# A change to a kernel

A Trainium2 kernel in raw Bass. Each change is traced through the code before it is run; then its result is given, and at the end why.

## The inputs

From the reference program:

~~~python
kernel_name = 'mk_flamingo_gated_d4_seqx_r8_4bab1d'
~~~

The reference program's inputs, by name, type and shape:

~~~text
x: float32 [16, 128, 128]
ctx_1024: float32 [16, 128, 128]
itok_SxS2_0_2016: int32 [128, 128]
g_xattn: float32 [4]
g_ffn: float32 [4]
L0_xattn_Wg: float32 [128, 8]
L0_xattn_bg: float32 [8]
L0_xattn_W1: float32 [8, 128, 512]
L0_xattn_b1: float32 [8, 512]
L0_xattn_W2: float32 [8, 512, 128]
L0_xattn_b2: float32 [8, 128]
L0_ffn_w1: float32 [512, 128]
L0_ffn_b1: float32 [512]
L0_ffn_w2: float32 [128, 512]
L0_ffn_b2: float32 [128]
L1_xattn_Wq: float32 [128, 128]
L1_xattn_Wk: float32 [128, 128]
L1_xattn_Wv: float32 [128, 128]
L1_xattn_Wo: float32 [128, 128]
L1_ffn_sel_w: float32 [1024, 128]
L1_ffn_sel_b: float32 [1024]
L1_ffn_comp_w: float32 [8, 128, 128]
L1_ffn_comp_b: float32 [8, 128]
L2_xattn_igate_w: float32 [8, 384]
L2_xattn_igate_b: float32 [8]
L2_xattn_fgate_w: float32 [8, 384]
L2_xattn_fgate_b: float32 [8]
L2_xattn_rpe: float32 [2017, 128]
L2_xattn_ln_w: float32 [128]
L2_xattn_ln_b: float32 [128]
L2_ffn_router_w: float32 [8, 128]
L2_ffn_w1: float32 [8, 128, 512]
L2_ffn_b1: float32 [8, 512]
L2_ffn_w2: float32 [8, 512, 128]
L2_ffn_b2: float32 [8, 128]
L3_xattn_Wq: float32 [128, 128]
L3_xattn_Wk: float32 [128, 128]
L3_xattn_Wv: float32 [128, 128]
L3_xattn_gru_wi: float32 [384, 128]
L3_xattn_gru_wh: float32 [384, 128]
L3_xattn_gru_bi: float32 [384]
L3_xattn_gru_bh: float32 [384]
L3_xattn_slot_norm_w: float32 [128]
L3_xattn_input_norm_w: float32 [128]
L3_ffn_W1: float32 [512, 128]
L3_ffn_b1: float32 [512]
L3_ffn_W2: float32 [128, 512]
L3_ffn_b2: float32 [128]
~~~

## The kernel

This version passes the check below. Parts that the changes do not touch are left out, as marked.

~~~python
import concourse.bass as bass
from concourse import mybir
from contextlib import ExitStack
B, S, D = 16, 128, 128
T = B * S
CW = 512
NCH = T // CW
BC = CW // S
E, F = 8, 512
FT = F // 128
NH1, HD1 = 16, D // 16
BLK, NBLK = 64, S // 64
NC = 8
NH2, HD2 = 8, D // 8
HALF = B // 2
CAP = int(S * 2.0 / E) + 1
ITERS = 3
LAYERS = 8
# ... lines 19 to 23 left out
COL_AT = {}
# ... lines 25 to 27 left out
def flamingo_kernel(nc, ins, out, stop=LAYERS):
    f32, bf16, f16, f8, i32 = (mybir.dt.float32, mybir.dt.bfloat16, mybir.dt.float16,
                               mybir.dt.float8e4, mybir.dt.int32)
    ALU, ACT, AX = mybir.AluOpType, mybir.ActivationFunctionType, mybir.AxisListType.X
    ADD, SUB, MUL, MAX, MIN = ALU.add, ALU.subtract, ALU.mult, ALU.max, ALU.min
    with ExitStack() as ctx:
        def sb(name, shape, dt=f32):
            return ctx.enter_context(nc.sbuf_tensor(name, shape, dt))
        def sem(name):
            return ctx.enter_context(nc.semaphore(name))
        xT = sb("xT", [D, T])
        nT = sb("nT", [D, T])
        cT = sb("cT", [D, T])
        big = sb("big", [128, 20480])
        wA = big[:, 0:2 * E * F]
# ... lines 43 to 53 stand in the diff
        idx = sb("idx", [128, S], i32)
        vx = sb("vx", [S, B * NH2 * (HD2 + 1)])
        y4 = sb("y4", [128, CW])
        small = sb("small", [128, 2048])
        identb = sb("identb", [128, 128], bf16)
        maskb = sb("maskb", [128, S], bf16)
        hm16b = sb("hm16b", [128, NH1], bf16)
        gkv = sb("gkv", [128, B * 2 * NH2])
        ones = sb("ones", [128, 128])
        eps5 = sb("eps5", [128, 1])
        eps6 = sb("eps6", [128, 1])
        one1 = sb("one1", [128, 1])
        gt = sb("gt", [128, LAYERS])
# ... lines 67 to 69 left out
        ps = ctx.enter_context(nc.psum_tensor("ps", [128, 8 * 512], f32))
        def bank(n, w=512):
            return ps[:, 512 * n:512 * n + w]
        def col(name, j=0):
            at = COL_AT[name][0] + j
            return wcols[:, at:at + 1]
        ident = consts[:, 0:128]
        tri = consts[:, 128:256]
        mean_w = consts[:, 256:384]
        maskneg = consts[:, 384:512]
        centre_w = consts[:, 512:640]
        hm16 = consts[:, 640:640 + NH1]
        hm8 = consts[:, 640 + NH1:640 + NH1 + NH2]
# ... lines 83 to 88 stand in the diff
        gru_w = wA[:, 3 * D:9 * D]
        l3f_w = wA[:, 9 * D:9 * D + 2 * F]
        tern = wA[:, 9 * D + 2 * F:9 * D + 3 * F].bitcast(f16)
        def cs(c):
            return slice(c * CW, (c + 1) * CW)
        def tok(b):
            return slice(b * S, (b + 1) * S)
        LOADS = {"const": 1, "cols": 3, "gate": 1, "ctx": 2, "l0f": 2, "l1x": 1, "l1f": 1, "l2x": 1, "l2f": 1, "l3": 3}
        LOADS.update({"x0": 1, "x1": 1})
        LOADS.update({"experts%d" % j: 8 if stop > 5 else 4 for j in range(E // 2)})
# ... lines 99 to 104 left out
        s_x = sem("x_updated")
        s_cen = sem("ln_centred")
# ... lines 107 to 109 left out
        s_norm = sem("ln_normed")
# ... lines 111 to 115 left out
        def loaded(eng, k, n=None):
            eng.wait_ge(s_load[k], 16 * (n or LOADS[k]))
        block = ctx.enter_context(nc.Block())
        class Chain:
            def __init__(self, eng, s):
                self.eng, self.s, self.n = eng, s, 0
            def __call__(self, ins):
                self.n += 1
                ins.then_inc(self.s, 1)
                self.eng.wait_ge(self.s, self.n)
        def sems(layer, names):
            return {k: sem(layer + "_" + k) for k in names.split()}
# ... lines 128 to 134 stand in the diff
        M5 = sems("moe5", "logit exp_in exp score scT_ps sel sel_ps ntok_ps ntok onehot gval xg_ps xg xg_lo gT_ps gT "
                  "up act down y ytok_ps ytok out_ps")
        X6 = sems("slot", "csq pn side_ps side sq var rstd s_ps ein e attn "
                  "u_ps rinv u rz_ps g_ps rz t n slots")
        F7 = sems("ffn7", "sum thr tern up act lo lo_pool down")
        ORDER = [("cen", 0), ("cen", 1), ("var", 0), ("cen", 2), ("var", 1), ("cen", 3), ("var", 2), ("var", 3)]
        CEN = (4, 0, 0, 0, 4, 0, 3, 0)
        VAR = (2, 4, 6, 6, 0, 6, 0, 4)
        SPLIT = (0, 7)
        def pe_norm(te, i):
            if i == 0:
                loaded(te, "const")
            if i == 4:
                te.wait_ge(F3["best"], NC * NCH // 2)
                te.wait_ge(F3["cand"], NC * NCH // 2)
                te.wait_ge(X4["peT_act"], PG)
            for part, c in ORDER:
                n = NCH * i + c
                if part == "cen":
                    if i == 0:
                        loaded(te, "x1" if c else "x0")
                    else:
                        te.wait_ge(s_x, NCH * (i - 1) + c + 1)
                    te.matmul(bank(CEN[i] + c), centre_w, xT[:, cs(c)], start=True, stop=True).then_inc(s_cen, 1)
                else:
# ... lines 160 to 162 left out
                    te.matmul(bank(VAR[i] + c % 2), mean_w, nT[:, cs(c)], start=True, stop=True).then_inc(s_var, 1)
            te.wait_ge(s_norm, NCH * (i + 1))
        def act_norm(act, link, i):
            if i == 0:
                act.wait_ge(s_set, 4)
            for part, c in ORDER:
                n = NCH * i + c
                if part == "cen":
                    act.wait_ge(s_cen, n + 1)
                    act.activation(nT[:, cs(c)], bank(CEN[i] + c), ACT.Square).then_inc(s_sq, 1)
                else:
                    act.wait_ge(s_var, n + 1)
                    link(act.activation(nT[:, cs(c)], bank(VAR[i] + c % 2), ACT.Ln, bias=eps5[:]))
                    act.activation(nT[:, cs(c)], nT[:, cs(c)], ACT.Exp, scale=-0.5).then_inc(s_rstd, 1)
        def dve_norm(dve, i):
            for c in range(NCH):
                n = NCH * i + c
                dve.wait_ge(s_rstd, n + 1)
                dve.tensor_tensor(nT[:, cs(c)], bank(CEN[i] + c), nT[:, cs(c)], MUL).then_inc(s_norm, 1)
                if i in SPLIT:
                    m = NCH * SPLIT.index(i) + c
                    dve.wait_ge(s_norm, n + 1)
                    dve.tensor_copy(x16[:, c, 0, :], nT[:, cs(c)]).then_inc(s_hi, 1)
                    dve.wait_ge(s_hi, m + 1)
                    dve.tensor_tensor(x16[:, c, 1, :], nT[:, cs(c)], x16[:, c, 0, :], SUB).then_inc(s_lo, 1)
        W_UP = 64.0
# ... lines 189 to 193 left out
        PARTS = ((0, 0), (1, 0), (0, 1))
# ... lines 195 to 197 left out
        def sm(at, n=B * E):
            return small[:, at:at + n]
# ... lines 200 to 211 left out
        def dve_w_lo(dve, e):
            dve.wait_ge(M0["w_hi"], e + 1)
            dve.scalar_tensor_tensor(w16[:, e, 1, :], stage[:, e % 4, :], W_UP, w16[:, e, 0, :], MUL, SUB).then_inc(M0["w16"], 1)
# ... lines 215 to 220 left out
        def act_w_hi(act, e):
            loaded(act, "experts%d" % (e // 2), 4)
            act.activation(w16[:, e, 0, :], stage[:, e % 4, :], ACT.Copy, scale=W_UP).then_inc(M0["w_hi"], 1)
# ... lines 224 to 265 left out
        def pe_moe_out(te, c):
# ... lines 267 to 271 left out
            for t in range(BC):
                dst = bank(6)[:, t * S:(t + 1) * S]
# ... lines 274 to 276 left out
        def act_moe(act):
            act.wait_ge(M0["w_hi"], 1)
            act_w_hi(act, 1)
            for k in range(NCH * E):
                for f in range(FT):
# ... lines 282 to 288 left out
                    act.activation(h16[:, k % 2, 0, f, :], bank(f), ACT.Relu, bias=b, scale=1 / W_UP).then_inc(M0["act"], 1)
                if k + 2 < E:
                    act_w_hi(act, k + 2)
                if k == 0:
                    act.wait_ge(M0["exp_in"], 1)
                    act.activation(ex, ex, ACT.Exp).then_inc(M0["exp"], 1)
                if k % E == E // 2 + 1:
                    act.wait_ge(M0["combT_ps"], k // E + 1)
                    act.activation(combT[:, cs(k // E)], ps[0:E, 3584:4096], ACT.Copy).then_inc(M0["combT"], 1)
        def dve_moe_lo(dve, k):
            for f in range(FT):
                dve.wait_ge(M0["act"], FT * k + f + 1)
                dve.tensor_tensor(h16[:, k % 2, 1, f, :], h32[:, f, :], h16[:, k % 2, 0, f, :], SUB).then_inc(M0["lo"], 1)
        def dve_moe(dve):
            for k in range(NCH * E):
# ... lines 304 to 311 left out
                for t in range(BC):
                    y = bank(4 + k % 2)[:, t * D:(t + 1) * D]
                    w = comb_dn[:, c * BC + t, e:e + 1]
                    if e == 0:
                        ins_ = dve.tensor_scalar(acc[:, t, :], y, w, None, MUL)
                    else:
                        ins_ = dve.scalar_tensor_tensor(acc[:, t, :], y, w, acc[:, t, :], MUL, ADD)
                ins_.then_inc(M0["acc"], 1)
# ... lines 320 to 323 left out
        def dve_moe_out(dve, c):
            dve.wait_ge(M0["out_ps"], c + 1)
            dve.scalar_tensor_tensor(xT[:, cs(c)], bank(6), gt[:, 0:1], xT[:, cs(c)], MUL, ADD).then_inc(s_x, 1)
# ... lines 327 to 332 left out
        def dve_layer0(dve, link):
            loaded(dve, "cols")
            loaded(dve, "gate")
            dve.tensor_tensor(ctx_w[:, E:], gate_w[:, 2 * NH2:4 * NH2], gate_w[:, 4 * NH2:6 * NH2], ADD).then_inc(X4["ctx_w"], 1)
# ... lines 337 to 345 left out
            dve.tensor_tensor(gkv[:].rearrange("p (b g) -> p b g", b=B), ctx_ps[:, :, E:], gb, ADD).then_inc(X4["gkv"], 1)
            link(dve.tensor_reduce(red, lg, AX, MAX))
            dve.tensor_tensor(ex, lg, per_b(red), SUB).then_inc(M0["exp_in"], 1)
# ... lines 349 to 358 left out
            dve.wait_ge(M0["exp"], 1)
# ... lines 360 to 367 left out
        w2q = small[:, 0:FT * D // 4].bitcast(f8).rearrange("p (t d) -> p t d", t=FT)
        hq = work[:, 0:2 * FT * CW // 4].bitcast(f8).rearrange("p (r t n) -> p r t n", r=2, t=FT)
        o16 = work[:, 2048:2048 + CW].bitcast(f16).rearrange("p (r n) -> p r n", r=2)
        def pe_layer1(te):
            pe_norm(te, 1)
            loaded(te, "l0f")
            for c in range(NCH + 1):
                if c < NCH:
                    for f in range(FT):
                        if c:
# ... lines 378 to 383 stand in the diff
                    te.wait_ge(F1["act"], FT * (k + 1))
                    if k >= 2:
                        te.wait_ge(F1["o16"], k - 1)
                    for f in range(FT):
                        mm = te.matmul(bank(4 + k % 2), w2q[:, f, :], hq[:, k % 2, f, :],
                                       start=(f == 0), stop=(f == FT - 1))
                    mm.then_inc(F1["down"], 1)
        def act_layer1(act, link):
            act_norm(act, link, 1)
            loaded(act, "l0f")
            act.activation(w2q, l0f_w2.rearrange("p (t d) -> p t d", t=FT), ACT.Copy,
                           saturate=False).then_inc(F1["w2q"], 1)
            link(act.activation(bq16[:], col("l0f_b2"), ACT.Copy))
            link(act.activation(bq[:], bq16[:], ACT.Copy))
            for c in range(NCH + 1):
                if c < NCH:
                    for f in range(FT):
                        act.wait_ge(F1["up"], FT * c + f + 1)
                        if c >= 2:
# ... lines 403 to 408 stand in the diff
                    if k >= 2:
                        act.wait_ge(s_x, NCH + k - 1)
                    act.activation(o16[:, k % 2, :], bank(4 + k % 2), ACT.Identity, bias=bq[:]).then_inc(F1["o16"], 1)
# ... lines 412 to 615 stand in the diff
        best = work[:, 4096:4096 + CW2]
        take = work[:, 5120:5120 + 2 * CW2].bitcast(i32).rearrange("p (r n) -> p r n", r=2)
        def pe_layer3(te):
            pe_norm(te, 3)
            loaded(te, "l1f")
            for k in range(NC * NCH // 2):
                n = NC - 1 - k % NC
                for w, first_bank, done in ((n, 0, "sel"), (NC + n, 4, "comp")):
                    if done == "sel" and k >= 2:
# ... lines 625 to 627 left out
                    at = first_bank + (2 * (k % 2) if done == "sel" else 0)
# ... lines 629 to 635 left out
        def act_layer3(act, link):
            act_norm(act, link, 3)
            for k in range(NC * NCH // 2):
# ... lines 639 to 641 left out
                dst = val[:, k // NC, :] if k % NC == 0 else cand[:, k % 2, :]
                act.activation(dst, ps[:, 2048:2048 + CW2], ACT.Identity,
                               bias=col("l1f_comp_b", NC - 1 - k % NC)).then_inc(F3["cand"], 1)
                for r in range(2):
                    act.wait_ge(X4["peT_ps"], 2 * k + r + 1)
                    act.activation(*turned(k, r), ACT.Copy).then_inc(X4["peT_act"], 1)
        def dve_layer3(dve, link):
            dve_norm(dve, 3)
            for k in range(NC * NCH // 2):
# ... lines 651 to 656 left out
                if k % NC == 0:
                    dve.tensor_scalar(best, sel, b, None, ADD).then_inc(F3["best"], 1)
                    continue
                dve.scalar_tensor_tensor(take[:, k % 2, :], sel, b, best, ADD, ALU.is_ge).then_inc(F3["take"], 1)
                dve.scalar_tensor_tensor(best, sel, b, best, ADD, MAX).then_inc(F3["best"], 1)
# ... lines 662 to 664 left out
                if k % NC == NC - 1:
                    dve.wait_ge(F3["picked"], picks(k))
                    for r in range(2):
                        c = 2 * (k // NC) + r
                        dve.scalar_tensor_tensor(xT[:, cs(c)], v[:, r * CW:(r + 1) * CW], gt[:, 3:4], xT[:, cs(c)], MUL, ADD).then_inc(s_x, 1)
# ... lines 670 to 678 left out
        qblk = big[:, 0:B * S * NH2].rearrange("p (b v h) -> p b v h", b=B, v=S)
# ... lines 680 to 692 left out
        PER_STEP = 2
        IN_L0 = PER_STEP * NCH * E
        qhalf = big[:, 0:QR * NH2 // 2 * S].rearrange("p (r j v) -> p r j v", r=QR, j=NH2 // 2)
        def pool_gather(pool, v0, v1):
            for v in range(v0, v1):
                if v:
                    pool.wait_ge(s_gather, 16 * v)
                pool.indirect_dma_start(out=pe[:, v * D:(v + 1) * D], out_offset=None, in_=ins["rpe"],
                                        in_offset=bass.IndirectOffsetOnAxis(ap=idx[:, v:v + 1], axis=0)).then_inc(s_gather, 16)
        def pool_layer4(pool, link):
            pool.wait_ge(s_x, NCH)
            pool.memset(vx4[:, :, :, HD2:HW2], 1.0).then_inc(X4["ones"], 1)
        def pool_queries(pool):
            pool.wait_ge(s_norm, NCH * 5)
            for h in QBLK_POOL:
                pool.tensor_scalar(qblk[:, :, :, h].rearrange("p b v -> p (b v)"), nT[:], hm8[:, h:h + 1],
                                   None, MUL).then_inc(X4["qblk"], 1)
# ... lines 710 to 729 left out
        def pe_layer4(te):
# ... lines 731 to 758 left out
            for st in range(B + 4):
                if st < B:
# ... lines 761 to 764 left out
                    for j in range(2):
                        half = slice(64 * j, 64 * j + 64)
# ... lines 767 to 795 left out
        def act_layer4(act, link):
            act_norm(act, link, 4)
            act.wait_ge(s_norm, NCH * 5)
            for h in QBLK_ACT:
                act.activation(qblk[:, :, :, h].rearrange("p b v -> p (b v)"), nT[:], ACT.Copy,
                               scale=hm8[:, h:h + 1]).then_inc(X4["qblk"], 1)
# ... lines 802 to 809 left out
            for st in range(B + 4):
                if st < B:
                    if st >= 2:
                        act.wait_ge(X4["c"], st - 1)
                    for j in range(2):
                        act.wait_ge(X4["d_ps"], 2 * st + j + 1)
                        for h in range(4 * j, 4 * j + 4):
                            g = st * NH2 + h
                            ins_ = act.activation(dx[:, st % 2, h, :], bank(4 + j)[:, (h % 4) * S:(h % 4 + 1) * S], ACT.Exp,
# ... lines 819 to 830 left out
        def dve_layer4(dve, link):
# ... lines 832 to 843 left out
            for f in range(0, PG, 2):
# ... lines 845 to 851 left out
                if f == AT_CM - 4:
# ... lines 853 to 857 left out
                    for t in range(3):
                        src = crest if t else ncm
# ... lines 860 to 862 left out
                if f in (AT_CM + 2, AT_CM + 4, AT_CM + 6):
                    t = (f - AT_CM) // 2 - 1
                    ins_ = dve.tensor_tensor(cmblk[:, t, :, :], cmp3[:, t, :].unsqueeze(1).to_broadcast([128, NH2, S]),
# ... lines 866 to 874 left out
            for st in range(B + 4):
# ... lines 876 to 889 left out
                wide = [128, BC, NH2, HD2]
# ... lines 891 to 931 left out
        XG_END = 9 * D + 2 * F + E * EW
# ... lines 933 to 938 left out
        def parts5(e, j):
            at = big[:, XG_END + j * F:XG_END + (j + 1) * F] if e == 0 else loaded5(e - 1, j)
# ... lines 941 to 945 left out
        def pe_context(te, n0, n1):
            for n in range(n0, n1):
# ... lines 948 to 952 left out
                dst = bank(6 + n % 2)
# ... lines 954 to 966 left out
        def act_context(act, link, n0, n1):
            for n in range(n0, n1):
                stage, c = n // NCH, n % NCH
                act.wait_ge(X6["side_ps"], n + 1)
                src = bank(6 + n % 2)
                if stage == 0:
                    link(act.activation(kq[:, cs(c)], src, ACT.Ln, bias=eps6[:]))
                    ins_ = act.activation(kq[:, cs(c)], kq[:, cs(c)], ACT.Exp, scale=-0.5)
                elif stage == 1:
                    ins_ = act.activation(kq[:, cs(c)], src, ACT.Copy, scale=D ** -0.5)
                elif stage == 2:
                    ins_ = act.activation(kq[:, cs(c)], src, ACT.Copy, scale=col("slot_w"))
# ... lines 979 to 1079 left out
        def act_layer5(act, link):
# ... lines 1081 to 1094 left out
            for u in range(FT * E):
# ... lines 1096 to 1101 left out
                for dst in (h32_5[:, u % 3, :], h16_5[:, e % 2, 0, f, :]):
                    ins_ = act.activation(dst.rearrange("p (r n) -> p r n", r=2), pair(u % 3), ACT.Gelu,
# ... lines 1104 to 1112 left out
        def dve_gval(dve, c):
            wide = [128, BC * E, CAP]
# ... lines 1115 to 1118 left out
        def dve_layer5(dve, link):
# ... lines 1120 to 1123 left out
            dve.tensor_tensor(ex, pl, per_b(red), SUB).then_inc(M5["exp_in"], 1)
# ... lines 1125 to 1131 left out
            src, dst = scT, pick_a
            for r in range(CAP // 8):
                link(dve.max(top8, src))
                link(dve.match_replace(dst, top8, src, -1.0))
                src, dst = dst, (pick_b if dst is pick_a else pick_a)
            for r in range(CAP % 8):
# ... lines 1138 to 1140 left out
                src, dst = dst, src
# ... lines 1142 to 1146 left out
            wide = [128, BC * E, CAP]
# ... lines 1148 to 1163 left out
            for e in range(E + 1):
# ... lines 1165 to 1169 left out
                if e:
                    dve.wait_ge(M5["down"], e)
                    for r in range(2):
                        ins_ = dve.tensor_scalar(yT5[:, r * HALF:(r + 1) * HALF, e - 1, :],
# ... lines 1174 to 1298 left out
        def pool_layer7(pool, link):
            pool.wait_ge(F7["thr"], 2)
            for j in range(2):
# ... lines 1302 to 1304 left out
                ins_ = pool.tensor_tensor(t, w, t, SUB)
# ... lines 1306 to 1335 left out
        def act_layer7(act, link):
            act_norm(act, link, 7)
            for c in range(NCH):
                for f in range(FT):
# ... lines 1340 to 1344 left out
                    ins_ = act.activation(h32[:, f, :], bank(f), ACT.Gelu, bias=col("l3f_b1", f))
                    if f < FT // 2:
                        ins_ = act.activation(h16[:, c % 2, 0, f, :], bank(f), ACT.Gelu, bias=col("l3f_b1", f))
# ... lines 1348 to 1363 left out
        def _(sp):
            def load(k, dst, name, at=0):
                sp.dma_start(dst, ins[name][:, at:at + dst.shape[-1]]).then_inc(s_load[k], 16)
# ... lines 1367 to 1387 left out
            sp.wait_ge(s_x, NCH)
            load("l1f", l1f_w[:], "l1f_w")
            sp.dma_start(vx4[:, :, :, 0:HD2], ins["ctok"]).then_inc(s_load["l2x"], 16)
# ... lines 1391 to 1401 left out
            for c in range(NCH):
                sp.wait_ge(s_x, NCH * (stop - 1) + c + 1)
                sp.dma_start(out[:, cs(c)], xT[:, cs(c)]).then_inc(s_out, 16)
            sp.wait_ge(s_out, 16 * NCH)
        @block.gpsimd
        def _(pool):
# ... lines 1408 to 1424 left out
        def _(te):
# ... lines 1426 to 1428 left out
        def _(act):
            link = Chain(act, s_act)
            loaded(act, "cols")
            act.activation(gt[:], rows[:, 0:LAYERS], ACT.Tanh).then_inc(s_g, 1)
            act.preload_act_table_set(LN_EXP)
            act.activation(identb[:], ident, ACT.Copy).then_inc(s_g, 1)
            act.activation(maskb[:], maskneg, ACT.Copy).then_inc(s_g, 1)
            act.activation(hm16b[:], hm16, ACT.Copy).then_inc(s_g, 1)
# ... lines 1437 to 1439 left out
        def _(dve):
# ... lines 1441 to 1443 left out
def lay_out(i):
    import numpy as np
    a = {k: np.asarray(v) for k, v in i.items()}
    def two(x):
        return x.reshape(x.shape[0], -1)
# ... lines 1449 to 1452 left out
    cols = {"l0x_b1": tiles(a["L0_xattn_b1"]), "l0f_b1": tiles(a["L0_ffn_b1"]), "l0f_b2": a["L0_ffn_b2"][:, None],
            "l1f_sel_b": a["L1_ffn_sel_b"].reshape(D, NC), "l1f_comp_b": a["L1_ffn_comp_b"].T,
            "ln_w": a["L2_xattn_ln_w"][:, None], "ln_b": a["L2_xattn_ln_b"][:, None],
            "l2f_b1": tiles(a["L2_ffn_b1"]), "l2f_b2": a["L2_ffn_b2"].T, "gru_bi": tiles(a["L3_xattn_gru_bi"]), "gru_bh": tiles(a["L3_xattn_gru_bh"]),
            "slot_w": a["L3_xattn_slot_norm_w"][:, None], "input_w": a["L3_xattn_input_norm_w"][:, None],
            "l3f_b1": tiles(a["L3_ffn_b1"]), "l3f_b2": a["L3_ffn_b2"][:, None]}
    p = np.arange(128)
    consts = np.concatenate([
        np.eye(128), p[:, None] <= p[None, :], np.full((128, 128), 1.0 / D),
# ... lines 1462 to 1474 stand in the diff
        "idxT": a["itok_SxS2_0_2016"].T, "rpe": a["L2_xattn_rpe"],
        "wcols": cat([cols[n] for n, _ in COLS], axis=1), "consts": consts.astype(np.float32),
        "rows": np.broadcast_to(row, (128, row.size)),
# ... lines 1478 to 1484 stand in the diff
        "l3x_w": cat([a["L3_xattn_Wq"], a["L3_xattn_Wk"].T, a["L3_xattn_Wv"].T], axis=1),
        "gru_w": cat([a["L3_xattn_gru_wi"].T, a["L3_xattn_gru_wh"].T], axis=1),
        "l3f_w": cat([a["L3_ffn_W1"].T, two(a["L3_ffn_W2"].T.reshape(FT, 128, D).transpose(1, 0, 2))], axis=1),
    }
    return {k: np.ascontiguousarray(v) for k, v in arrays.items()}
def build(nc, arrays, stop=LAYERS):
    ins = {k: nc.dram_tensor("in_" + k, list(v.shape), mybir.dt.from_np(v.dtype), kind="ExternalInput").ap()
           for k, v in arrays.items()}
    out = nc.dram_tensor("out_xT", [D, T], mybir.dt.float32, kind="ExternalOutput").ap()
# ... lines 1494 to 1503 left out
~~~

## The check

Each version is built for the chip and then run in the instruction-level simulator with its race detector on. The run must end, and the outputs must be finite and agree with the reference within bounds. A version can fail by a data race, a semaphore race, a deadlock, NaN or inf, wrong values, a read of memory that it has not written, or a refusal by the build. The simulator fills memory that was never written with NaN and refuses most reads of bytes that still belong to an earlier tile.

## Change 1, to the kernel above

~~~diff
--- before.py
+++ after.py
@@ -43,11 +43,11 @@
         work = big[:, 2 * E * F:20480]
         pe = sb("pe", [128, S * D])
         wcols = sb("wcols", [128, NCOL])
-        consts = sb("consts", [128, 5 * 128 + NH1 + 2 * NH2 + CAP + NH2 // 2])
+        consts = sb("consts", [128, 5 * 128 + NH1 + 2 * NH2 + CAP + NH2 // 2 + 170])
         rows = sb("rows", [128, LAYERS + E + 2 * NH2])
         ctx_w = sb("ctx_w", [D, E + 2 * NH2])
         l0x_b2 = sb("l0x_b2", [E, D])
-        l1x_w = sb("l1x_w", [D, 4 * D])
+        l1x_w = sb("l1x_w", [D, 7 * D])
         l1f_w = sb("l1f_w", [D, 2 * NC * D])
         gate_w = sb("gate_w", [D, 3 * 2 * NH2])
         l2f_wr = sb("l2f_wr", [D, E])
@@ -83,6 +83,12 @@
         every8 = consts[:, 640 + NH1 + NH2:640 + NH1 + 2 * NH2]
         places = consts[:, 640 + NH1 + 2 * NH2:640 + NH1 + 2 * NH2 + CAP]
         hm4 = consts[:, 640 + NH1 + 2 * NH2 + CAP:640 + NH1 + 2 * NH2 + CAP + NH2 // 2]
+        at2 = 640 + NH1 + 2 * NH2 + CAP + NH2 // 2
+        head4 = consts[:, at2:at2 + 4]
+        minus4 = consts[:, at2 + 4:at2 + 8]
+        of_half = consts[:, at2 + 8:at2 + 10]
+        to_keys = consts[:, at2 + 10:at2 + 138]
+        sum_w = consts[:, at2 + 138:at2 + 170]
         l0f_w1 = work[:, 11264:11264 + F]
         l0f_w2 = work[:, 11776:11776 + F]
         l3x_w = wA[:, 0:3 * D]
@@ -128,7 +134,7 @@
         MOE = "w_hi w16 logit exp_in exp comb combT_ps combT up act lo down acc out_ps"
         M0 = sems("moe0", MOE)
         F1 = sems("ffn1", "w2q up act down o16")
-        A2 = sems("attn2", "vset k_ps v_ps k low v kblk s exp_in exp fill filled pv o")
+        A2 = sems("attn2", "proj_ps hi low v kblk qblk s mx mT mblk st exp pv on y_ps")
         F3 = sems("ffn3", "sel comp take best cand picked")
         X4 = sems("mlstm", "ctx_w gkv peT_ps peT_act gate_ps absf lnf logf csum_ps aT_ps a cm "
                   "cmT_ps mld emx ones qblk qhalf khop_ps khop_act khop_dve cmblk qk d_ps d c h_ps h vin rs hn ht_ps y")
@@ -378,6 +384,7 @@
                             te.wait_ge(F1["act"], FT * (c - 1) + f + 1)
                         te.matmul(bank(f), l0f_w1[:, f * 128:(f + 1) * 128], nT[:, cs(c)],
                                   start=True, stop=True).then_inc(F1["up"], 1)
+                    pe_keys(te, c)
                 if c:
                     k = c - 1
                     te.wait_ge(F1["w2q"], 1)
@@ -403,6 +410,8 @@
                             act.wait_ge(F1["down"], c - 1)
                         act.activation(hq[:, c % 2, f, :], bank(f), ACT.Relu, bias=col("l0f_b1", f),
                                        saturate=False).then_inc(F1["act"], 1)
+                    act.wait_ge(A2["proj_ps"], 2 * c + 1)
+                    act.activation(kT[:, 0, cs(c)], bank(6), ACT.Copy).then_inc(A2["hi"], 1)
                 if c:
                     k = c - 1
                     act.wait_ge(F1["down"], k + 1)
@@ -412,204 +421,222 @@
         def dve_layer1(dve, link):
             dve_norm(dve, 1)
             for c in range(NCH + 1):
+                if c < NCH:
+                    dve_keys(dve, c)
                 if c:
                     k = c - 1
                     dve.wait_ge(F1["o16"], c)
                     dve.scalar_tensor_tensor(xT[:, cs(k)], o16[:, k % 2, :], gt[:, 1:2], xT[:, cs(k)], MUL, ADD).then_inc(s_x, 1)
-        WEIGHT1 = 2.0
-        VW = 2 * (HD1 + 1)
-        vext = wA[:, 0:B * NH1 * VW].rearrange("p (b h w) -> p b h w", b=B, h=NH1)
-        kT = wA[:, B * NH1 * VW:B * NH1 * VW + T].bitcast(f16).rearrange("p (r n) -> p r n", r=2)
+        vext = wA[:, 0:B * NH1 * 2 * HD1].rearrange("p (b h w) -> p b h w", b=B, h=NH1)
+        kT = wA[:, B * NH1 * 2 * HD1:B * NH1 * 2 * HD1 + T].bitcast(f16).rearrange("p (r n) -> p r n", r=2)
         qT = nT[:].bitcast(f16).rearrange("p (c r n) -> p c r n", c=NCH, r=2)
-        kblk = work[:, 0:4096].bitcast(f16).rearrange("p (s r h k) -> p s r h k", s=2, r=2, h=NH1)
+        KS, QS = 3, 2
+        qblk1 = work[:, 0:1024].bitcast(f16).rearrange("p (s r j q) -> p s r j q", s=QS, r=2, j=4)
+        mblk = work[:, 1024:2048].rearrange("p (s j q) -> p s j q", s=2, j=4)
+        kblk = work[:, 2560:4096].bitcast(f16).rearrange("p (s r j k) -> p s r j k", s=KS, r=2, j=4)
+        pr = work[:, 4096:8192].rearrange("p (s t j q) -> p s t j q", s=2, t=4, j=4)
+        on = work[:, 8192:12288].rearrange("p (s j b q) -> p s j b q", s=2, j=4, b=BC)
+        mxp = sm(0, 256).rearrange("p (s t w) -> p s t w", s=2, t=4)
+        rsum = sm(512, 512)
         Q_SCALE = HD1 ** -0.5
-        pr = work[:, 4096:8192].rearrange("p (r h k) -> p r h k", r=2, h=NH1)
-        prT = work[:, 8192:12288].rearrange("p (r h q) -> p r h q", r=2, h=NH1)
-        mx = sm(0, NH1 * NBLK // 2)
-        rs = sm(32, NH1 * NBLK)
-        o_a = sm(64, 128).rearrange("p (h w) -> p h w", h=NH1)
-        o_b = sm(192, 128).rearrange("p (h w) -> p h w", h=NH1)
-        otok = sm(512, 512).rearrange("p (b d) -> p b d", b=BC)
-        oT = sm(1024, 512)
-        y2 = sm(1536, 512)
-        HH = NH1 // 2
-        STEPS = 2 * B
-        CS = 2 * BC
-        TURNS = []
-        for _t in range(STEPS + 5):
-            if _t == 0 or _t < STEPS - 1 and _t % CS == CS - 1:
-                TURNS.append((_t, ("q", (_t + 1) // CS)))
-            if 2 <= _t < STEPS + 2:
-                TURNS += [(_t, ("t", _t - 2, j)) for j in range(2)]
-            if _t >= CS + 3 and (_t - 3) % CS == 0:
-                TURNS.append((_t, ("o", (_t - 3) // CS - 1)))
-            if _t >= CS + 4 and (_t - 4) % CS == 0:
-                TURNS.append((_t, ("y", (_t - 4) // CS - 1)))
-        def fill_at(*what):
-            return [w for _, w in TURNS].index(what) + 1
+        def quad(t):
+            return slice(32 * t, 32 * t + 32)
+        def pe_keys(te, c):
+            if c == 0:
+                loaded(te, "l1x")
+            else:
+                te.wait_ge(A2["low"], c)
+                te.wait_ge(A2["v"], c)
+            te.matmul(bank(6), l1x_w[:, D:2 * D], cT[:, cs(c)], start=True, stop=True).then_inc(A2["proj_ps"], 1)
+            for t in range(BC):
+                mm = te.matmul(bank(7)[:, t * D:(t + 1) * D], cT[:, tok(c * BC + t)], l1x_w[:, 2 * D:3 * D], start=True, stop=True)
+            mm.then_inc(A2["proj_ps"], 1)
+        def dve_keys(dve, c):
+            dve.wait_ge(A2["hi"], c + 1)
+            dve.tensor_tensor(kT[:, 1, cs(c)], bank(6), kT[:, 0, cs(c)], SUB).then_inc(A2["low"], 1)
+            dve.wait_ge(A2["proj_ps"], 2 * c + 2)
+            wide = [128, BC * NH1, 2, HD1]
+            dve.tensor_tensor(vext[:, c * BC:(c + 1) * BC, :, :].rearrange("p b h (g w) -> p (b h) g w", g=2),
+                              bank(7).rearrange("p (n w) -> p n w", w=HD1).unsqueeze(2).to_broadcast(wide),
+                              of_half.unsqueeze(1).unsqueeze(3).to_broadcast(wide), MUL).then_inc(A2["v"], 1)
+        def pe_queries(te, c):
+            te.matmul(bank(1), l1x_w[:, 0:D], nT[:, cs(c)], start=True, stop=True).then_inc(A2["proj_ps"], 1)
+        def pe_scores(te, b, t, part):
+            p, r = PARTS[part]
+            return te.matmul(bank(t), qT[quad(t), b // BC, p, b % BC * S:(b % BC + 1) * S], kblk[quad(t), b % KS, r, :, :],
+                             start=(part == 0), stop=(part == 2))
+        def pe_turned(te, b, t, part):
+            if part == 3:
+                return te.matmul(bank(4 + t % 2), to_keys[quad(t), :], mblk[quad(t), b % 2, :, :], start=False, stop=True)
+            p, r = PARTS[part]
+            return te.matmul(bank(4 + t % 2), kT[quad(t), p, tok(b)], qblk1[quad(t), b % QS, r, :, :],
+                             start=(part == 0), stop=False)
+        def pe_maxima(te, b):
+            te.wait_ge(A2["mx"], 2 * b + 2)
+            te.transpose(bank(2)[:, 0:128], mxp[:, b % 2, :, :].rearrange("p t w -> p (t w)"), ident).then_inc(A2["mT"], 1)
+        def pe_values(te, b):
+            te.wait_ge(A2["exp"], 2 * b + 2)
+            if b:
+                te.wait_ge(A2["on"], b)
+            for j in range(4):
+                for t in range(4):
+                    te.matmul(bank(6)[32 * t:32 * t + 2 * HD1, j * S:(j + 1) * S], vext[:, b, 4 * t + j, :], pr[:, b % 2, t, j, :],
+                              start=True, stop=True)
+            for t in range(4):
+                mm = te.matmul(bank(7)[quad(t), :], sum_w, pr[:, b % 2, t, :, :], start=True, stop=True)
+            mm.then_inc(A2["pv"], 1)
+        def pe_project(te, c):
+            te.wait_ge(A2["on"], BC * (c + 1))
+            for j in range(4):
+                mm = te.matmul(bank(0), l1x_w[:, (3 + j) * D:(4 + j) * D], on[:, c % 2, j, :, :], start=(j == 0), stop=(j == 3))
+            mm.then_inc(A2["y_ps"], 1)
         def pe_layer2(te):
+            te.wait_ge(A2["low"], NCH)
+            te.wait_ge(A2["v"], NCH)
             pe_norm(te, 2)
-            loaded(te, "l1x")
-            for c in range(NCH):
-                te.matmul(bank(c), l1x_w[:, D:2 * D], cT[:, cs(c)], start=True, stop=True).then_inc(A2["k_ps"], 1)
+            pe_queries(te, 0)
+            te.wait_ge(A2["low"], NCH + 1)
+            te.wait_ge(A2["v"], NCH)
+            te.wait_ge(A2["kblk"], 1)
+            for u in range(2):
+                for part in range(3):
+                    for t in (2 * u, 2 * u + 1):
+                        mm = pe_scores(te, 0, t, part)
+                mm.then_inc(A2["s"], 1)
+            te.wait_ge(A2["kblk"], 2)
+            te.wait_ge(A2["mx"], 1)
+            for part in range(3):
+                for t in (0, 1):
+                    mm = pe_scores(te, 1, t, part)
+            mm.then_inc(A2["s"], 1)
+            pe_maxima(te, 0)
+            for b in range(B + 2):
+                if b + 2 < B and (b + 2) % BC == 0:
+                    te.wait_ge(A2["mx"], 2 * b + 3)
+                    pe_queries(te, (b + 2) // BC)
+                if b >= BC + 1 and (b - BC - 1) % BC == 0:
+                    if b + 1 < B:
+                        te.wait_ge(A2["mx"], 2 * b + 3)
+                    pe_project(te, (b - BC - 1) // BC)
+                if b < B:
+                    te.wait_ge(A2["mblk"], b + 1)
+                    te.wait_ge(A2["qblk"], b + 1)
+                    if b:
+                        te.wait_ge(A2["exp"], 2 * b)
+                    for part in range(4):
+                        for t in (0, 1):
+                            mm = pe_turned(te, b, t, part)
+                        if part == 3:
+                            mm.then_inc(A2["st"], 1)
+                        elif b + 1 < B:
+                            for t in (2, 3):
+                                mm = pe_scores(te, b + 1, t, part)
+                            if part == 2:
+                                mm.then_inc(A2["s"], 1)
+                if 1 <= b <= B:
+                    pe_values(te, b - 1)
+                if b + 1 < B:
+                    pe_maxima(te, b + 1)
+                if b < B:
+                    te.wait_ge(A2["exp"], 2 * b + 1)
+                    if b + 2 < B:
+                        te.wait_ge(A2["kblk"], b + 3)
+                        te.wait_ge(A2["mx"], 2 * b + 3)
+                        if (b + 2) % BC == 0:
+                            te.wait_ge(A2["low"], NCH + (b + 2) // BC + 1)
+                        if b >= BC + 1 and (b - BC - 1) % BC == 0:
+                            te.wait_ge(s_x, 2 * NCH + (b - BC - 1) // BC + 1)
+                    for part in range(4):
+                        for t in (2, 3):
+                            mm = pe_turned(te, b, t, part)
+                        if part == 3:
+                            mm.then_inc(A2["st"], 1)
+                        elif b + 2 < B:
+                            for t in (0, 1):
+                                mm = pe_scores(te, b + 2, t, part)
+                            if part == 2:
+                                mm.then_inc(A2["s"], 1)
+        def pool_spread(pool, dst, src):
+            wide = [128, 2, 4, S]
+            return pool.tensor_tensor(dst, src.unsqueeze(2).to_broadcast(wide),
+                                      head4.unsqueeze(1).unsqueeze(3).to_broadcast(wide), MUL)
+        def pool_keys(pool, b):
+            pool.wait_ge(A2["low"], b // BC + 1)
+            if b >= KS:
+                pool.wait_ge(A2["s"], 2 * (b - KS) + 2)
+            pool_spread(pool, kblk[:, b % KS, :, :, :], kT[:, :, tok(b)]).then_inc(A2["kblk"], 1)
+        def pool_layer2(pool, link):
+            for b in range(KS - 1):
+                pool_keys(pool, b)
             for b in range(B):
-                mm = te.matmul(bank(4 + b // BC)[:, (b % BC) * D:(b % BC + 1) * D], cT[:, tok(b)],
-                               l1x_w[:, 2 * D:3 * D], start=True, stop=True)
-                if b % BC == BC - 1:
-                    mm.then_inc(A2["v_ps"], 1)
-            te.wait_ge(A2["low"], NCH)
-            te.wait_ge(A2["v"], 2 * NCH)
-            def fill(*what):
-                n = fill_at(*what) - 1
-                if n >= 2:
-                    te.wait_ge(A2["filled"], n - 1)
-                    last = TURNS[n - 2][1]
-                    if last[0] == "q":
-                        te.wait_ge(A2["low"], NCH + last[1] + 1)
-                return bank(4 + n % 2)
-            for t in range(STEPS + 5):
-                if t < STEPS:
-                    b, j = t // 2, t % 2
-                    if (t, ("q", (t + 1) // CS)) in TURNS:
-                        c = (t + 1) // CS
-                        te.matmul(fill("q", c), l1x_w[:, 0:D], nT[:, cs(c)], start=True, stop=True).then_inc(A2["fill"], 1)
-                    if t % CS == 0:
-                        te.wait_ge(A2["low"], NCH + t // CS + 1)
-                    if b:
-                        te.wait_ge(A2["kblk"], b)
-                    if t >= 2:
-                        te.wait_ge(A2["exp_in"], t - 1)
-                    for n in range(2):
-                        for i, (p, r) in enumerate(PARTS):
-                            mm = te.matmul(bank(2 * j + n), qT[:, b // BC, p, b % BC * S:(b % BC + 1) * S],
-                                           kblk[:, b % 2, r, HH * j + 4 * n:HH * j + 4 * n + 4, :], start=(i == 0), stop=(i == 2))
-                    mm.then_inc(A2["s"], 1)
-                if 2 <= t < STEPS + 2:
-                    u = t - 2
-                    a, j = u // 2, u % 2
-                    te.wait_ge(A2["exp"], u + 1)
-                    for n in range(2):
-                        dst = fill("t", u, n)
-                        for h in range(4):
-                            mm = te.transpose(dst[:, h * S:(h + 1) * S], pr[:, a % 2, HH * j + 4 * n + h, :], ident)
-                        mm.then_inc(A2["fill"], 1)
-                if t >= CS + 3 and (t - 3) % CS == 0:
-                    c = (t - 3) // CS - 1
-                    te.wait_ge(A2["o"], BC * (c + 1))
-                    dst = fill("o", c)
-                    for n in range(BC):
-                        mm = te.transpose(dst[:, n * S:(n + 1) * S], otok[:, n, :], ident)
-                    mm.then_inc(A2["fill"], 1)
-                if t >= CS + 4 and (t - 4) % CS == 0:
-                    c = (t - 4) // CS - 1
-                    te.wait_ge(A2["filled"], fill_at("o", c))
-                    te.matmul(fill("y", c), l1x_w[:, 3 * D:4 * D], oT, start=True, stop=True).then_inc(A2["fill"], 1)
-                if 3 <= t < STEPS + 3:
-                    u = t - 3
-                    a, j = u // 2, u % 2
-                    te.wait_ge(A2["filled"], fill_at("t", u, 1))
-                    if a >= 2 and j == 0:
-                        te.wait_ge(A2["o"], a - 1)
-                    for h in range(HH * j, HH * (j + 1)):
-                        mm = te.matmul(bank(6 + a % 2)[:, h * VW:(h + 1) * VW], prT[:, a % 2, h, :], vext[:, a, h, :],
-                                       start=True, stop=True)
-                    if j:
-                        mm.then_inc(A2["pv"], 1)
-        def pool_layer2(pool, link):
-            pool.wait_ge(s_x, NCH)
-            link(pool.memset(wA[:, 0:B * NH1 * VW], 0.0))
-            link(pool.memset(vext[0:64, :, :, HD1:HD1 + 1], 1.0))
-            pool.memset(vext[64:128, :, :, VW - 1:VW], 1.0).then_inc(A2["vset"], 1)
-            for b in range(1, B):
-                pool.wait_ge(A2["low"], b // BC + 1)
-                if b >= 2:
-                    pool.wait_ge(A2["s"], 2 * (b - 1))
-                spread_keys(pool, b).then_inc(A2["kblk"], 1)
+                if b:
+                    v = IN_L0 + 2 * (b - 1)
+                    pool_gather(pool, v, v + 1)
+                if b + KS - 1 < B:
+                    pool_keys(pool, b + KS - 1)
+                if b:
+                    pool_gather(pool, v + 1, v + 2)
+                pool.wait_ge(A2["low"], NCH + b // BC + 1)
+                if b >= QS:
+                    pool.wait_ge(A2["st"], 2 * (b - QS) + 2)
+                pool_spread(pool, qblk1[:, b % QS, :, :, :],
+                            qT[:, b // BC, :, b % BC * S:(b % BC + 1) * S]).then_inc(A2["qblk"], 1)
             pool_gather(pool, IN_L0 + 2 * (B - 1), S)
-        def spread_keys(eng, b):
-            for r in range(2):
-                if b:
-                    v = IN_L0 + 2 * (b - 1) + r
-                    pool_gather(eng, v, v + 1)
-                ins_ = eng.tensor_tensor(kblk[:, b % 2, r, :, :], kT[:, r, tok(b)].unsqueeze(1).to_broadcast([128, NH1, S]),
-                                         hm16.unsqueeze(2).to_broadcast([128, NH1, S]), MUL)
-            return ins_
+        def act_queries(act, c):
+            act.wait_ge(A2["proj_ps"], 2 * NCH + c + 1)
+            act.activation(qT[:, c, 0, :], bank(1), ACT.Copy, scale=Q_SCALE).then_inc(A2["hi"], 1)
         def act_layer2(act, link):
             act_norm(act, link, 2)
-            act.wait_ge(A2["vset"], 1)
-            for c in range(NCH):
-                act.wait_ge(A2["k_ps"], c + 1)
-                act.activation(kT[:, 0, cs(c)], bank(c), ACT.Copy).then_inc(A2["k"], 1)
-            for c in range(NCH):
-                act.wait_ge(A2["v_ps"], c + 1)
-                for half in range(2):
-                    p = slice(64 * half, 64 * half + 64)
-                    act.activation(vext[p, c * BC:(c + 1) * BC, :, half * (HD1 + 1):half * (HD1 + 1) + HD1],
-                                   bank(4 + c)[p, :].rearrange("p (b h w) -> p b h w", b=BC, h=NH1),
-                                   ACT.Copy).then_inc(A2["v"], 1)
-            for t in range(STEPS + 5):
-                for n, (at, what) in enumerate(TURNS):
-                    if at != t:
-                        continue
-                    act.wait_ge(A2["fill"], n + 1)
-                    src = bank(4 + n % 2)
-                    if what[0] == "q":
-                        ins_ = act.activation(qT[:, what[1], 0, :], src, ACT.Copy, scale=Q_SCALE)
-                    elif what[0] == "t":
-                        a, h = (t - 2) // 2, HH * (t % 2) + 4 * what[2]
-                        if a >= 2:
-                            act.wait_ge(A2["pv"], a - 1)
-                        ins_ = act.activation(prT[:, a % 2, h:h + 4, :], src.rearrange("p (h q) -> p h q", h=4), ACT.Copy)
-                    elif what[0] == "o":
-                        ins_ = act.activation(oT, src, ACT.Copy)
-                    else:
-                        if what[1]:
-                            act.wait_ge(s_x, 2 * NCH + what[1])
-                        ins_ = act.activation(y2, src, ACT.Copy, scale=gt[:, 2:3])
-                    ins_.then_inc(A2["filled"], 1)
-                if t < STEPS:
-                    b, hs_ = t // 2, slice(HH * (t % 2), HH * (t % 2 + 1))
-                    act.wait_ge(A2["exp_in"], t + 1)
-                    act.activation(pr[:, b % 2, hs_, :], pr[:, b % 2, hs_, :], ACT.Exp).then_inc(A2["exp"], 1)
+            act_queries(act, 0)
+            for b in range(B):
+                if b + 2 < B and (b + 2) % BC == 0:
+                    act_queries(act, (b + 2) // BC)
+                if b >= 2:
+                    act.wait_ge(A2["pv"], b - 1)
+                for u in range(2):
+                    act.wait_ge(A2["st"], 2 * b + u + 1)
+                    act.activation(pr[:, b % 2, 2 * u:2 * u + 2, :, :].rearrange("p t j q -> p (t j q)"), ps[:, 2048:3072],
+                                   ACT.Exp).then_inc(A2["exp"], 1)
+        def dve_queries(dve, c):
+            dve.wait_ge(A2["hi"], NCH + c + 1)
+            dve.scalar_tensor_tensor(qT[:, c, 1, :], bank(1), Q_SCALE, qT[:, c, 0, :], MUL, SUB).then_inc(A2["low"], 1)
+        def dve_reduce(dve, b, u):
+            dve.wait_ge(A2["s"], 2 * b + u + 1)
+            dve.tensor_reduce(mxp[:, b % 2, 2 * u:2 * u + 2, 0:8],
+                              ps[:, 1024 * u:1024 * (u + 1)].rearrange("p (t g k) -> p t g k", t=2, k=BLK),
+                              AX, MAX).then_inc(A2["mx"], 1)
+        def dve_maxima(dve, b):
+            dve.wait_ge(A2["mT"], b + 1)
+            dve.tensor_tensor(mblk[:, b % 2, :, :], bank(2)[:, 0:128].unsqueeze(1).to_broadcast([128, 4, S]),
+                              minus4.unsqueeze(2).to_broadcast([128, 4, S]), MUL).then_inc(A2["mblk"], 1)
         def dve_layer2(dve, link):
             dve_norm(dve, 2)
-            for c in range(NCH):
-                dve.wait_ge(A2["k"], c + 1)
-                dve.tensor_tensor(kT[:, 1, cs(c)], bank(c), kT[:, 0, cs(c)], SUB).then_inc(A2["low"], 1)
-            dve.wait_ge(A2["low"], 1)
-            spread_keys(dve, 0)
-            for t in range(STEPS + 6):
-                if (t, ("q", (t + 1) // CS)) in TURNS:
-                    c, n = (t + 1) // CS, fill_at("q", (t + 1) // CS)
-                    dve.wait_ge(A2["filled"], n)
-                    dve.scalar_tensor_tensor(qT[:, c, 1, :], bank(4 + (n - 1) % 2), Q_SCALE, qT[:, c, 0, :], MUL, SUB).then_inc(A2["low"], 1)
-                if t < STEPS:
-                    b, j = t // 2, t % 2
-                    hs_ = slice(HH * j, HH * (j + 1))
-                    dve.wait_ge(A2["s"], t + 1)
-                    sc = ps[:, 1024 * j:1024 * (j + 1)].rearrange("p (g k) -> p g k", k=BLK)
-                    link(dve.tensor_reduce(mx, sc, AX, MAX))
-                    if b >= 2:
-                        dve.wait_ge(A2["fill"], fill_at("t", t - 4, 1))
-                    dve.tensor_tensor(pr[:, b % 2, hs_, :].rearrange("p h (g k) -> p (h g) k", k=BLK), sc,
-                                      mx.unsqueeze(2).to_broadcast([128, HH * NBLK, BLK]), SUB).then_inc(A2["exp_in"], 1)
-                    dve.wait_ge(A2["exp_in"], t + 1)
-                if 4 <= t < STEPS + 4 and t % 2 == 0:
-                    a = (t - 4) // 2
+            dve.wait_ge(s_norm, 3 * NCH)
+            link(dve.memset(mxp, 0.0))
+            dve.memset(bank(6), 0.0)
+            dve_queries(dve, 0)
+            dve_reduce(dve, 0, 0)
+            dve_reduce(dve, 0, 1)
+            dve_reduce(dve, 1, 0)
+            dve_maxima(dve, 0)
+            for b in range(B + 2):
+                if b + 2 < B and (b + 2) % BC == 0:
+                    dve_queries(dve, (b + 2) // BC)
+                if b >= BC + 1 and (b - BC - 1) % BC == 0:
+                    c = (b - BC - 1) // BC
+                    dve.wait_ge(A2["y_ps"], c + 1)
+                    dve.scalar_tensor_tensor(xT[:, cs(c)], bank(0), gt[:, 2:3], xT[:, cs(c)], MUL, ADD).then_inc(s_x, 1)
+                if b + 1 < B:
+                    dve_reduce(dve, b + 1, 1)
+                    dve_maxima(dve, b + 1)
+                if 1 <= b <= B:
+                    a = b - 1
                     dve.wait_ge(A2["pv"], a + 1)
-                    if a % BC == 0 and a:
-                        dve.wait_ge(A2["fill"], fill_at("o", a // BC - 1))
-                    pv = bank(6 + a % 2, NH1 * VW).rearrange("p (h g w) -> p h g w", h=NH1, g=NBLK)
-                    rs2 = rs.rearrange("p (h g) -> p h g", g=NBLK)
-                    link(dve.reciprocal(rs2, pv[:, :, :, HD1]))
-                    dve.tensor_tensor(o_a, pv[:, :, 0, 0:HD1], rs2[:, :, 0:1].to_broadcast([128, NH1, HD1]), MUL)
-                    link(dve.scalar_tensor_tensor(o_b, pv[:, :, 1, 0:HD1], WEIGHT1,
-                                                  rs2[:, :, 1:2].to_broadcast([128, NH1, HD1]), MUL, MUL))
-                    dve.tensor_tensor(otok[:, a % BC, :].rearrange("p (h w) -> p h w", h=NH1), o_a, o_b, ADD).then_inc(A2["o"], 1)
-                if t >= CS + 5 and (t - 5) % CS == 0:
-                    c = (t - 5) // CS - 1
-                    dve.wait_ge(A2["filled"], fill_at("y", c))
-                    dve.tensor_tensor(xT[:, cs(c)], xT[:, cs(c)], y2, ADD).then_inc(s_x, 1)
+                    link(dve.reciprocal(rsum, bank(7)))
+                    dve.tensor_tensor(on[:, a // BC % 2, :, a % BC, :], bank(6).rearrange("p (j q) -> p j q", j=4),
+                                      rsum.rearrange("p (j q) -> p j q", j=4), MUL).then_inc(A2["on"], 1)
+                if b + 2 < B:
+                    dve_reduce(dve, b + 2, 0)
         CW2 = 2 * CW
         val = work[:, 0:2 * CW2].rearrange("p (r n) -> p r n", r=2)
         cand = work[:, 2048:2048 + 2 * CW2].rearrange("p (r n) -> p r n", r=2)
@@ -1462,13 +1489,23 @@
         np.where(p[:, None] > p[None, :], NEG, 0.0), np.eye(128) - 1.0 / D,
         p[:, None] // HD1 == np.arange(NH1)[None, :], p[:, None] // HD2 == np.arange(NH2)[None, :],
         p[:, None] % NH2 == np.arange(NH2)[None, :], np.broadcast_to(np.arange(1, CAP + 1), (128, CAP)),
-        p[:, None] // HD2 % (NH2 // 2) == np.arange(NH2 // 2)[None, :]], axis=1)
+        p[:, None] // HD2 % (NH2 // 2) == np.arange(NH2 // 2)[None, :],
+        p[:, None] // HD1 % 4 == np.arange(4)[None, :],
+        np.where((p[:, None] % 32 < 8) & (p[:, None] % 32 // 2 == np.arange(4)[None, :]), -1.0, 0.0),
+        p[:, None] // BLK == np.arange(2)[None, :],
+        (p[:, None] % 32 < 8) & (p[:, None] % 2 == p[None, :] // BLK),
+        np.where(np.arange(32)[None, :] < HD1, p[:, None] < BLK,
+                 np.where(np.arange(32)[None, :] < 2 * HD1, 0.5 * (p[:, None] >= BLK), 1.0))], axis=1)
     gates = np.stack([a["g_xattn"], a["g_ffn"]], 1).reshape(-1)
     row = np.concatenate([gates, a["L0_xattn_bg"], a["L2_xattn_igate_b"], a["L2_xattn_fgate_b"]])
     sel = a["L1_ffn_sel_w"].reshape(D, NC, D).transpose(2, 1, 0)
     comp = a["L1_ffn_comp_w"].transpose(2, 0, 1)
     gate = np.concatenate([a["L2_xattn_igate_w"], a["L2_xattn_fgate_w"]]).reshape(2 * NH2, 3, D).transpose(2, 1, 0)
     cat = np.concatenate
+    wo_rows = np.zeros((4, 32, 4, D), np.float32)
+    wo_heads = a["L1_xattn_Wo"].T.reshape(4, 4, HD1, D).transpose(0, 2, 1, 3)
+    wo_rows[:, 0:HD1], wo_rows[:, HD1:2 * HD1] = wo_heads, wo_heads
+    wo_rows = wo_rows.reshape(128, 4, D)
     arrays = {
         "xT": a["x"].reshape(T, D).T, "cT": a["ctx_1024"].reshape(T, D).T,
         "ctok": a["ctx_1024"].transpose(1, 0, 2).reshape(S, B, NH2, HD2),
@@ -1478,7 +1515,7 @@
         "l0x_wg": a["L0_xattn_Wg"], "l0x_b2": a["L0_xattn_b2"],
         "l0x_w1": two(a["L0_xattn_W1"].transpose(1, 0, 2)), "l0x_w2": w2(a["L0_xattn_W2"]),
         "l0f_w1": a["L0_ffn_w1"].T, "l0f_w2": two(a["L0_ffn_w2"].T.reshape(FT, 128, D).transpose(1, 0, 2)),
-        "l1x_w": cat([a["L1_xattn_" + n].T for n in ("Wq", "Wk", "Wv", "Wo")], axis=1),
+        "l1x_w": cat([a["L1_xattn_" + n].T for n in ("Wq", "Wk", "Wv")] + [two(wo_rows)], axis=1),
         "l1f_w": cat([two(sel), two(comp)], axis=1), "gate_w": two(gate),
         "l2f_wr": a["L2_ffn_router_w"].T,
         "l2f_w1": two(a["L2_ffn_w1"].transpose(1, 0, 2)), "l2f_w2": w2(a["L2_ffn_w2"]),
~~~

### Trace

1. The hunks in order.
 - `consts` grows by 170 columns and `l1x_w` from 4*D to 7*D.
 - Views `head4`, `minus4`, `of_half`, `to_keys`, `sum_w` (4+4+2+128+32 = 170).
 - A2 semaphores renamed.
 - pe_layer1 calls `pe_keys` (banks 6, 7); act_layer1 copies bank 6 to `kT` hi; dve_layer1 calls `dve_keys`.
 - Layer 2 rewritten: scores in banks 0-3, turned scores in 4-5, maxima and mT in 2, values in 6, sums in 7, queries in 1, projection in 0.
 - Host: new constants, `wo_rows`, `l1x_w`.

2. Space. Growth is 170*4 + 384*4 = 2216 bytes per partition. Visible: xT, nT, cT 24576; big 81920; pe 65536; vx 16*8*17*4 = 8704; small 8192; y4 2048; l1f_w 8192. Several allocations are left out, so the total cannot be formed. The growth is small.

3. Host shapes. The Wq, Wk, Wv pieces give 3*128 columns and `two(wo_rows)` 4*128, so 7*D. Constants: 4, 4, 2, 128, 32 columns. `sum_w` broadcasts (1,32) against (128,1) to (128,32). The mixed bool and float concatenation becomes float. The slices fit `at2+170`.

4. Layer 1 memory. `kT` sits at wA 16*16*16 = 4096 to 6144; `vext` at 0 to 4096. wA is 8192 wide. Who else uses wA in layer 1? Layer 0 expert weights probably do; `act_norm(1)` and s_x order after layer 0. Are layer-0 readers of wA finished when act writes kT at c=0? That write waits on proj_ps 1, made by PE after pe_norm(1), whose final wait is s_norm 8. That norm follows all layer-0 s_x, hence all of the layer-0 output. `vext` by DVE comes after proj_ps 2, likewise. `work` 0:1024 is hq, 2048:2560 o16; new kblk starts 2560, qblk1 0:1024, mblk 1024:2048.

5. Could Pool's early `pool_keys(0)`, waiting only low >= 1, write kblk 2560:4096 while layer 1 still runs? hq is 2*4*512 fp8 elements, 2*FT*CW/4 = 1024 words; o16 ends at 2560. No overlap with 2560. `l0f_w1` is at 11264 and `l0f_w2` at 11776; `on` is 8192:12288, s=1 covering 10240:12288, written from b=4 by DVE well after layer 1. qblk1 at 0:1024 overlaps hq; Pool first waits low >= 5, which DVE raises after its layer-2 norm, after layer 1. Pool writing 2560:4096 with layer-0 data: low >= 1 follows layer 0. Is kblk size 3*2*4*128 f16 = 3072 f16 = 1536 words: 2560 to 4096. Exact.

6. Layer 1 PSUM. Norm 1: CEN[1]=0, VAR[1]=4, so banks 0-5. Layer-0 banks 6 and 7 were last read for `out_ps` and `combT`, before s_x. FFN1 up uses banks 0-3, down 4-5. `pe_keys(c)` writes banks 6, 7 after low c and v c. The four bank 7 matmuls write disjoint columns, each with start and no accumulation, fine. ACT reads bank 6 after proj_ps 2c+1; DVE reads bank 6 after hi c+1, and hi is raised by ACT's completion. So ACT and DVE never share bank 6 at once.

7. Layer 1 order for deadlock. PE c=1: up matmuls wait F1 act, then pe_keys waits low 1 and v 1. DVE iteration 0 does dve_keys(0): needs hi 1, from ACT iteration 0 after the four Relus. It proceeds. ACT iteration 4 needs down 4; PE c=4 delivers. No cycle.

8. Counts entering layer 2: proj_ps 8, hi 4, low 4, v 4. PE waits low 4, v 4, then norm 2 (CEN 0-3, VAR[2]=6, 7). Queries 0 write bank 1: norm 2 readers done at s_norm 12. proj_ps 9 meets ACT's `2 * NCH + c + 1` = 9. hi 5 then low 5. qT aliases nT: chunk c of qT is words 512c..512c+512, the same as nT chunk c; queries matmul reads it before proj_ps. Good.

9. DVE `dve.memset(bank(6), 0.0)` carries no increment. It covers rows 32t+16.. no: `2 * HD1` = 16 rows of each quadrant are written, the rest read by DVE's full-bank multiply. Does PE's write to bank 6 in values(0) follow it? It waits exp 2, which follows st, which follows mblk 1 by DVE, issued after many waited DVE operations. The memset completes before the queries' increment in engine order: strict FIFO, and dve_reduce waits intervene. Does DVE's memset follow readers of bank 6 for var? ACT reads VAR banks 6, 7 before s_rstd, before s_norm 12, which DVE waits. Closed. HD1 = 8, so each head holds 16 rows, two halves; `sum_w` column order 8, 8, then total: nonzero everywhere, so reciprocal is finite.

10. mxp: memset 0 then reduce fills 0:8 of each 32, with t 2, g = 512/64 = 8. The output is a 3-D [2,8]. The transpose gives row 32t+g, `minus4` picks row//2 == j, `to_keys` picks g parity. Key half matches. mxp 256 wide at small 0; rsum 512 to 1024; w2q occupies 0:128 of small, used in layer 1 only. Full transposed rows 8-31 are zero times zero. Fine.

11. Weight: half 1 carries 0.5 in sums, so weight 2 on the reciprocal, as WEIGHT1 = 2. vext rows: output rows 0-7 half 0, 8-15 half 1. wo duplicated across both. Correct.

12. Scores in banks. Row tile t writes bank t; interleaved matmuls with different row tiles t and t+1 hit different banks. `pe_turned` writes bank 4+t%2; t=0,1 to banks 4, 5; t=2,3 after exp 2b+1. In values, K is 128 and output quadrants vary. Bank 6 writes from 128-row matmuls. Scores with t=2,3 running beside turned t=0,1: distinct banks.

13. Bank 2 is shared: scores t=2, and mT. Sequence at b: pe_maxima(b+1) waits mx 2b+4, so scores u=1 of b+1 were reduced. DVE reads mT for dve_maxima(b+1), raising mblk b+2. Next write of bank 2 is scores(b+2, t=2) at iteration b+1, after mblk b+2. Closed. The second transposition for b=0 waits mx 2; scores (1; 0,1) sit in banks 0, 1.

14. The mx numbering: DVE order is 0/0, 0/1, 1/0, then per b: (b+1,1), (b+2,0). mx 2b+3 is reduce (b+1,0). PE scores (b+2, t=0,1) wait mx 2b+3: correct for banks 0, 1. Projection at b=5 writes bank 0 after mx 13, i.e. (6,0) reduced; next bank 0 writer waits s_x 9. Does `b=5` scores follow? yes. Queries at b=2 write bank 1 after mx 7; scores wait low 6. Last projection at b=17 skips mx; bank 0 last reduced (15,0), and mx 32 was awaited. Is b=17 covered: B+2 = 18, yes; 5, 9, 13, 17.

15. Deadlock over DVE order. DVE b=5: waits y_ps 1, needing on 4: raised at DVE b=4. PE b=5 projects early. mx 13 is (6,0), reduced at DVE b=4, fed by PE b=4. Fine. DVE b: reduce (b+1,1) needs PE b's first half, needing mblk b+1 and exp 2b. mT b+2 comes after pe_values(b-1), which waits on b-1: DVE raised on b-1 at iteration b-1. pv b follows. Good. ACT at b waits pv b-1. Good. ACT's act_queries at b=2 needs proj 10, PE b=2 start, whose mx 7 is DVE b=1. PE at b=2 then waits exp 4: ACT iteration 1. DVE queries at b=2 wait hi. No cycle.

16. Pool: qblk(b) waits low NCH + b//4 + 1. pool_keys(b+2) waits s 2(b-1)+2 at KS reuse: s 2b for b, reached at PE iteration b-1's first half... that half needs qblk b: produced earlier. Its kblk wait for b+3 sits in the second half. Fine. Pool's A2 low >= 1 waits count DVE only. Pool qblk st wait 2(b-2)+2 fine.

17. `on` reuse: slot a//4%2; writing a=8 at b=9 follows y_ps 2 in DVE order. pr reuse: ACT waits pv b-1. mblk reuse: slot written for b+1 after mT b+2 which PE issued after turned(b-1) second half; in-order PE completion closes it. mxp slot: reduce (b+2,0) rewrites slot b%2 after mT b+2. Layer 3's val and cand overwrite 0:4096 after s_x; the last turned scores precede that.

18. Legality: Pool's inputs are SBUF f16 with f32 head4. DVE `dve_keys` has one PSUM input. Matmul pairs f16 kT/qblk1 with f32 `to_keys`/mblk in one accumulation group, each matmul internally consistent. `pe_turned` row slices start at 32t, 96 included; the Trainium skill's tensor page permits 0/32/64/96. Row-tile ordering in one bank: turned t=0 then t=2 on bank 4 is separated by exp.

19. The forecast: a pass is likeliest. The riskiest access is bank 2, shared by scores and transposed maxima, closed by `te.wait_ge(A2["mblk"], b + 1)`. Residual doubts are left-out lines for loads of `l1x_w` and for Pool's gather timing.

Verdict before the run: it passes the check (chance of passing: 71 in 100).

### Result

The version failed with a data race.

~~~text
PsumBankConflict: PSUM bank conflict (core 0): DVE READ(ps) and the earlier PE WRITE(ps) both use PSUM bank 0, partitions 0-31, and nothing orders them: the earlier instruction is PE instruction #2865 and engine DVE is only synchronized with PE instructions through #2864.
Prior Instruction I-4238 :  PE Matmult wait:S[x_updated]>=9 out=[dt.float32@ps_set:[[4096, 128], [1, 512]]] in=[dt.float32@xT_set:[[2048, 128], [1, 512]], dt.float32@consts_set+512:[[879, 128], [1, 128]]] start_tensor_calc=True stop_tensor_calc=True tile_size=(128, 128) tile_position=(0, 0)  update:S[ln_centred]++1
Current Instruction I-9009 : DVE TensorScalarPtr wait:S[attn2_y_ps]>=4 out=[dt.float32@xT_set+1536:[[2048, 128], [1, 512]]] in=[dt.float32@ps_set:[[4096, 128], [1, 512]], dt.float32@gt_set+2:[[8, 128], [1, 1]], dt.float32@xT_set+1536:[[2048, 128], [1, 512]]] op0=AluOpType.mult reverse0=False op1=AluOpType.add reverse1=False apply_transpose=False is_tensor_scalar_addr=False is_scalar_tensor_tensor=True is_tensor_tensor_scan=False negate_second_output=False  update:S[x_updated]++1
~~~

## Trying a fix

The prior instruction, PE #2865, waits for `x_updated` 9 and multiplies `centre_w` by chunk 0 of `xT`: it is the first matmul of `pe_norm(te, 3)`, and `CEN[3]` is 0, so it writes bank 0. The current instruction is the DVE update of chunk 3 (`xT` + 1536), which reads the projection in bank 0 after `y_ps` 4; that count covers PE only through #2864. `pe_project` now uses bank 0 for every chunk. Chunks 0 to 2, at b = 5, 9 and 13, get an `s_x` wait in the second half, but b = 17 fails `if b < B`. Count 9 is chunk 0's update, long past. PE can wait for `s_x` 12 before leaving layer 2; moving one projection would need a bank change on both engines. Banks 1 to 3, 6 and 7 are released by `mx` 32, `mblk` 16 and `on` 16.

~~~diff
--- before.py
+++ after.py
@@ -557,4 +557,5 @@
                             if part == 2:
                                 mm.then_inc(A2["s"], 1)
+            te.wait_ge(s_x, 3 * NCH)
         def pool_spread(pool, dst, src):
             wide = [128, 2, 4, S]
~~~

The twelfth `s_x` increment comes from the very DVE instruction that reads bank 0 last, so norm 3 cannot write there earlier. DVE reaches it at its b = 17 after `y_ps` 4, which PE raises before the new wait, so no cycle arises. The count is 4 for each of three layers. The message reached the end of layer 2, so earlier races are unlikely; a hidden fault in later layers or in the values remains possible. Chance of passing: 87 in 100.

The patched version passed the check.

The run confirms that the race is gone and the values agree; the patched version was not run on a chip. The wait cures the fault. Given up is the overlap of norm 3's centring of chunks 1 and 2 with the update of chunk 3: their banks 1 and 2 are free, but they stand behind chunk 0's matmul in PE's order. The overlap of chunk 0's centring was the race itself. What needs `s_x` 12 is the write of bank 0, and with `ORDER` and `CEN` as they are that is norm 3's first matmul.

## Why change 1 failed

A quadrant of a PSUM bank may be rewritten by another engine only after its last reader, so the writer must be ordered after that reader, for instance by its increment or by that of a later compute instruction of its engine; here the reader is chunk 3's update.

A chip can meet the fault: the PSUM page of the Trainium skill says different engines on one bank and quadrant at once raise `PSUM_COLLISION` with wrong reads, and the code lets the centred data replace projection 3 (not run).

Before the change, the projection went to bank 4 or 5 and ACT copied it to `y2`.

The trace in hindsight. No step visited the exit from layer 2 into `pe_norm(te, 3)`. Steps 6 and 8 placed the norms of layers 1 and 2 by `CEN` and `VAR`, but norm 3 was never placed, though the change moved the projection into bank 0.

Step 14 asked about bank 0 and stopped at "next bank 0 writer waits s_x 9", which is the scores' wait for chunk 0. It then said of the last projection that `b=17` is covered, which only shows that the projection runs. Who writes bank 0 after it was not asked. Step 17 looked past the layer's end for SBUF only.

Step 19 therefore named bank 2, which was sound, as the riskiest access. Three counts were off by one, harmlessly: step 13 called the transposition that waits for `mx` 2 the second, but `pe_maxima(te, 0)` is the first; step 16 placed `s` 2b in PE iteration b-1, but the scores of batch b-1 end in iteration b-2 (or in the prelude), and step 5 dated slot 1 of `on` from `b=4`, but DVE writes batch 4 in its iteration `b = 5`.

To carry over. When a change moves a PSUM result to another bank, find the next writer of that bank, in the next layer too, and check that it is ordered after the last reader of the result. Here its wait counted the first chunk's reader, and the last chunk's was needed.
